# A change to a kernel

A Trainium2 kernel in raw Bass. Each change is traced through the code before it is run; then its result is given, and at the end why.

## The inputs

From the reference program:

~~~python
kernel_name = 'mk_decoder_postln_d1_seqx_r8_6158b8'
~~~

The reference program's inputs, by name, type and shape:

~~~text
x: float32 [32, 64, 128]
ctx_1024: float32 [32, 64, 128]
L0_attn_in_proj_w: float32 [384, 128]
L0_attn_in_proj_b: float32 [384]
L0_attn_out_proj_w: float32 [128, 128]
L0_attn_out_proj_b: float32 [128]
L0_xattn_Wq: float32 [128, 128]
L0_xattn_bq: float32 [128]
L0_xattn_Wk: float32 [128, 128]
L0_xattn_bk: float32 [128]
L0_xattn_Wv: float32 [128, 128]
L0_xattn_bv: float32 [128]
L0_xattn_Wo: float32 [128, 128]
L0_xattn_bo: float32 [128]
L0_ffn_sW1: float32 [1, 128, 512]
L0_ffn_sb1: float32 [1, 512]
L0_ffn_sW2: float32 [1, 512, 128]
L0_ffn_sb2: float32 [1, 128]
L0_ffn_rW1: float32 [15, 128, 256]
L0_ffn_rb1: float32 [15, 256]
L0_ffn_rW2: float32 [15, 256, 128]
L0_ffn_rb2: float32 [15, 128]
L0_ffn_gW: float32 [128, 15]
L0_ffn_gb: float32 [15]
~~~

## The kernel

This version passes the check below. Parts that the changes do not touch are left out, as marked.

~~~python
from contextlib import ExitStack
import concourse.bass as bass
from concourse import mybir
F32 = mybir.dt.float32
I32 = mybir.dt.int32
BF16 = mybir.dt.bfloat16
ALU = mybir.AluOpType
ACT = mybir.ActivationFunctionType
AX_X = mybir.AxisListType.X
P = 128
E = 128
S, B = 32, 64
T = S * B
NG = T // P
NC = 4
D = 8
# ... lines 17 to 23 stand in the diff
C_HG = 128
C_H4 = 132
C_N2 = 136
# ... lines 27 to 31 left out
NE = 15
FE = 256
NX = NE + 2
TOPK = 3
EW = FE + 2 * E + 2
ROOM = T + P
NT = TOPK * T // P + NE
NT += -NT % 4
NB = 8
XW = E + 2
ROWS = NE * ROOM + P
# ... lines 43 to 45 left out
def build(nc, x_t, x_n, ctx_t, w_pack, c_pack, b_col, b_row, e_w, e_b2, g_w, g_b, k_row, dst_rows, out):
# ... lines 47 to 52 left out
    x_srt = nc.dram_tensor("x_srt", [ROWS, XW], F32).ap()
    y_tok = nc.dram_tensor("y_tok", [NT * P + TOPK * T, E], F32).ap()
    with ExitStack() as ctx:
        def sb(name, shape, dt=F32):
            return ctx.enter_context(nc.sbuf_tensor(name, shape, dt))
        def sem(name):
            return ctx.enter_context(nc.semaphore(name))
        psum = ctx.enter_context(nc.psum_tensor("psum", [P, 8 * 512], F32))
        bank = [psum[:, 512 * i:512 * i + 512] for i in range(8)]
# ... lines 62 to 88 left out
        kv = sb("kv", [P, 2, NP, E])
        vx = sb("vx", [P, NP, 8, 2, 16])
# ... lines 91 to 93 left out
        res2 = sb("res2", [P, 2, 4, E])
# ... lines 95 to 99 left out
        gw = sb("gw", [P, NE])
        gb = sb("gb", [P, NE])
        kr = sb("kr", [P, K_END])
        dst = sb("dst", [P, NG * TOPK + NT], I32)
        tri = sb("tri", [P, P], BF16)
        ones = sb("ones", [P, P], BF16)
# ... lines 106 to 109 left out
        carry = sb("carry", [P, NC + 1, NE], BF16)
        rank = sb("rank", [P, 4, NE])
        sel = sb("sel", [P, 4 * TOPK, NE])
        idx = sb("idx", [P, NT], I32)
        slot = sb("slot", [P, NG * TOPK], mybir.dt.uint32)
        cnt = sb("cnt", [P, NE])
# ... lines 116 to 125 left out
        oh = sb("oh", [P, 4, TOPK, NE])
        gates = sb("gates", [P, NG, NE + 1])
# ... lines 128 to 133 left out
        k4_room = k4[:, :, :, :].rearrange("p a b c -> p (a b c)")
        vm_room = vm[:, :, :].rearrange("p b e -> p (b e)")
        orT = qm_room[:, 0:1024].rearrange("p (a b) -> p a b", a=2)
        x1T = xn[:, :, :].rearrange("p (c g) e -> p c (g e)", c=NC)
        km = qm_room[:, 1024:2048].rearrange("p (a h b) -> p a h b", a=2, h=4)
        q4 = qm_room[:, 2048:3072].rearrange("p (a h b) -> p a h b", a=2, h=4)
        ut = qm_room[:, 3072:3584].rearrange("p (a b) -> p a b", a=2)
        on = qm_room[:, 3584:4096].rearrange("p (a b) -> p a b", a=2)
        e2 = k4_room[:, 0:3072].rearrange("p (a b) -> p a b", a=3)
        orow = vm_room[:, NG * TOPK * XW:NG * TOPK * XW + 8 * E].rearrange("p (g e) -> p g e", e=E)
        pay = vm_room[:, 0:NG * TOPK * XW].rearrange("p (g k e) -> p g k e", g=NG, k=TOPK)
        x2 = pay[:, :, 0, 0:E]
        qn = res2
        acc = xT[:, :].rearrange("p (g e) -> p g e", e=E)
# ... lines 148 to 152 left out
        x2T = ctxT
        gT = kv_room[0:NE + 1, 3072:4096].rearrange("p (a b) -> p a b", a=2)
        xn_room = xn[:, :, :].rearrange("p g e -> p (g e)")
        hb = xn_room[:, 0:2048].rearrange("p (a b c) -> p a b c", a=2, b=2)
        big = k4_room[0:1, 3072:3072 + NT * NE]
        stage = kv_room[:, 0:5 * EW].rearrange("p (a b) -> p a b", a=5)
        xin = k4_room[:, 0:NB * XW].rearrange("p (a b) -> p a b", a=NB)
        o = NB * XW
        xinT = k4_room[:, o:o + 2 * P].rearrange("p (a b) -> p a b", a=2)
        o += 2 * P
        hl = k4_room[:, o:o + 4 * P].rearrange("p (a f b) -> p a f b", a=2, f=2)
        o += 4 * P
        yl = k4_room[:, o:o + NB * E].rearrange("p (a b) -> p a b", a=NB)
        ident = cst[:, C_ID:C_ID + P]
        m_n2 = cst[:, C_N2:C_N2 + 2]
        m_h2 = cst[:, C_H2:C_H2 + 2]
        m_hg = cst[:, C_HG:C_HG + 4]
        m_h4 = cst[:, C_H4:C_H4 + 4]
# ... lines 171 to 179 left out
        s_vn = sem("s_vn")
# ... lines 181 to 204 left out
        s_x2T = sem("s_x2T")
        s_lg = sem("s_lg")
        s_lgs = sem("s_lgs")
# ... lines 208 to 211 left out
        s_slot = sem("s_slot")
        s_pay = sem("s_pay")
        s_scat = sem("s_scat")
        s_cnt = sem("s_cnt")
# ... lines 216 to 232 left out
        s_gT = sem("s_gT")
        s_acc = sem("s_acc")
# ... lines 235 to 250 left out
        s_cqp = sem("s_cqp")
        s_cq = sem("s_cq")
        s_cqst = [sem(f"s_cqst{c}") for c in range(NC)]
# ... lines 254 to 259 stand in the diff
        s_ex2 = sem("s_ex2")
        s_recip2 = sem("s_recip2")
        s_pn2 = sem("s_pn2")
# ... lines 263 to 265 left out
        s_on = sem("s_on")
# ... lines 267 to 269 left out
        s_orT = sem("s_orT")
        s_y2 = sem("s_y2")
        s_xb2 = sem("s_xb2")
        s_ln2 = sem("s_ln2")
# ... lines 274 to 285 left out
        def _(sp):
# ... lines 287 to 292 left out
            for c in range(NC):
                sp.wait_ge(s_vn, c + 1)
# ... lines 295 to 341 left out
            for i in range(NP + 1):
                if i < NP:
                    sp.wait_ge(s_on, i + 1)
# ... lines 345 to 348 left out
                if i >= 1:
# ... lines 350 to 352 left out
                    sp.dma_start(orow[:, (i - 1) % 8, :], by_row(o_scr)[:, i - 1, :]).then_inc(s_orl[(i - 1) // 4], 16)
            sp.wait_ge(s_rtc, 6)
            sp.dma_start(x_srt[NE * ROOM:ROWS, :], pad[:, :]).then_inc(s_fill, 16)
            sp.wait_ge(s_ends, 1)
            for e in range(0, NE, 4):
# ... lines 358 to 360 left out
                for j in range(k):
                    sp.dma_start(x_srt[bass.ds(ends_of[j], P), :], pad[:, :]).then_inc(s_fill, 16)
            sp.wait_ge(s_fill, 16 * (NE + 1))
            sp.wait_ge(s_scat, 16 * NG * TOPK)
            sp.wait_ge(s_tab, 1)
            for t in range(NT):
# ... lines 367 to 372 left out
                sp.dma_start(xin[:, t % NB, :], x_srt[bass.ds(row_of[t % 4], P), :]).then_inc(s_xin[t % NB], 16)
# ... lines 374 to 386 left out
        def _(pe):
            pe.wait_ge(s_const, 48)
            def proj_v(c):
                pe.wait_ge(s_xT[c], 16)
                if c >= 2:
                    pe.wait_ge(s_vn, c - 1)
                for j in range(4):
                    g = 4 * c + j
                    mm = pe.matmul(bank[6 + c % 2][:, E * j:E * j + E], xT[:, P * g:P * g + P], w[:, W_V:W_V + E],
                                   start=True, stop=True)
                mm.then_inc(s_vproj, 1)
# ... lines 398 to 411 left out
            def scores(g):
# ... lines 413 to 417 left out
                for b in range(4):
                    o = 128 * j + 32 * b
                    mm = pe.matmul(bank[2 + g % 2][:, 128 * b:128 * b + 128], qm[:, c % 2, 4 * j + b, :],
                                   k4[:, c % 2, :, o:o + 32], start=(b == 0), stop=False, skip_group_check=True)
                mm.then_inc(s_sc, 1)
            def subtract_max(g):
                pe.wait_ge(s_mb, g + 1)
                pe.matmul(bank[2 + g % 2][:, :], neg_id[:, :], mb[:, g % 2, :].unsqueeze(2).broadcast_to([P, 16, 32]),
                          start=False, stop=True, skip_group_check=True).then_inc(s_sub, 1)
            def weighted(g):
# ... lines 428 to 431 left out
                for b in range(4):
                    mm = pe.matmul(bank[4 + g % 2][:, 128 * b:128 * b + 128], vm[:, 4 * g + b, :],
                                   pt[:, g % 2, 128 * b:128 * b + 128], start=True, stop=True)
                mm.then_inc(s_u, 1)
# ... lines 436 to 441 stand in the diff
                for h in range(4):
                    mm = pe.matmul(bank[6 + c % 2][:, E * j:E * j + E], u[:, h, :], wom[:, h, :],
                                   start=(h == 0), stop=(h == 3))
                mm.then_inc(s_y, 1)
            def proj_ctx(c):
# ... lines 447 to 449 left out
                for j in range(4):
                    g = 4 * i + j
                    mm = pe.matmul(bank[0][:, E * j:E * j + E], ctxT[:, P * g:P * g + P],
                                   w[:, (X_K, X_V)[h]:(X_K, X_V)[h] + E], start=True, stop=True)
                mm.then_inc(s_ckp, 1)
            def x1_turned(c):
                pe.wait_ge(s_x1, 4 * c + 4)
                for j in range(4):
                    mm = pe.transpose(bank[6 + c % 2][:, P * j:P * j + P], res[:, c % 2, j, :], ident)
                mm.then_inc(s_x1t, 1)
            def proj_cq(c):
                pe.wait_ge(s_x1T, c + 1)
                for j in range(4):
                    mm = pe.matmul(bank[6 + c % 2][:, E * j:E * j + E], x1T[:, c, P * j:P * j + P],
                                   w[:, X_Q:X_Q + E], start=True, stop=True)
                mm.then_inc(s_cqp, 1)
            pe.wait_ge(s_xT[0], 16)
            proj_q(0)
# ... lines 468 to 474 stand in the diff
                    scores(0)
                if i < NG:
                    subtract_max(i)
# ... lines 478 to 487 left out
                if i in CTX_STEPS:
                    proj_ctx(CTX_STEPS.index(i))
# ... lines 490 to 494 left out
                    proj_cq(i // 4 - 2)
            def kq_turned(p):
                pe.wait_ge(s_kvl[p // 4], 256)
# ... lines 498 to 507 stand in the diff
                    for n in range(2):
                        o = 256 * (h % 2)
                        mm = pe.matmul(bank[2 * (p % 2) + h // 2][64 * n:64 * n + 64, o:o + 256],
                                       km[:, p % 2, h, 64 * n:64 * n + 64], q4[:, p % 2, :, 64 * n:64 * n + 64],
                                       start=(h % 2 == 0), stop=False, skip_group_check=True)
                mm.then_inc(s_sc2, 1)
            def subtract_max2(p):
                pe.wait_ge(s_m2, p + 1)
                for k in range(2):
                    mm = pe.matmul(bank[2 * (p % 2) + k], neg_id[:, :], m2[:, p % 2, :].unsqueeze(1).broadcast_to([P, 8, B]),
                                   start=False, stop=True, skip_group_check=True)
                mm.then_inc(s_sub2, 1)
            def weighted2(p):
# ... lines 521 to 523 left out
                    pe.wait_ge(s_ot, p)
                for j in range(8):
                    mm = pe.matmul(bank[6][32 * (j % 4):32 * (j % 4) + 32, 128 * (j // 4):128 * (j // 4) + 128],
# ... lines 527 to 537 stand in the diff
                pe.wait_ge(s_ot, p + 1)
                if p >= 1:
                    pe.wait_ge(s_on, p)
                for j in range(2):
                    for h in range(2):
                        o = P * j + B * h
                        mm = pe.matmul(bank[7][0:64, P * j:P * j + P], ut[:, p % 2, o:o + B], id_h2[:, h, :],
                                       start=(h == 0), stop=(h == 1))
# ... lines 546 to 593 stand in the diff
                if k >= 2:
                    pe.wait_ge(s_ge, 2 * (k - 1))
                for a in range(2):
                    pe.matmul(bank[2 * (k % 2) + a], ew[:, NE + h, P * a:P * a + P], x2T[:, 512 * c:512 * c + 512],
                              start=True, stop=True).then_inc(s_h, 1)
            def shared_out(c, j):
# ... lines 600 to 608 stand in the diff
                                  ew[:, NE + k % 2, FE + E * a:FE + E * a + E], start=(k % 2 == 0 and a == 0), stop=False)
                mm = pe.matmul(o, gT[:, c % 2, P * j:P * j + P], b2[:, :], start=False, stop=True)
                if j == 3:
                    mm.then_inc(s_ye, 1)
# ... lines 613 to 621 left out
            for i in range(STEPS2):
                if 3 <= i < NP + 3:
                    weighted2(i - 3)
                if i < NP:
                    subtract_max2(i)
                if i + 2 < NP:
                    kq_turned(i + 2)
                if i + 1 < NP:
                    scores2(i + 1)
                if i >= 4:
                    o_by_token(i - 4)
# ... lines 633 to 672 stand in the diff
                shared_in(k)
            for j in range(4):
                shared_out(NC - 1, j)
            def tile_turned(t):
# ... lines 677 to 679 left out
                pe.transpose(bank[t % 2][:, 0:P], xin[:, t % NB, 0:E], ident).then_inc(s_xit, 1)
            def tile_in(t):
# ... lines 682 to 685 left out
                for a in range(2):
                    mm = pe.matmul(bank[2 + t % 2][:, P * a:P * a + P], stage[:, t % 5, P * a:P * a + P],
                                   xinT[:, t % 2, :], start=True, stop=True)
                mm.then_inc(s_hl, 1)
            def tile_out(t):
# ... lines 691 to 693 left out
                for a in range(2):
                    mm = pe.matmul(bank[6 + t % 2][:, 0:E], hl[:, t % 2, a, :],
                                   stage[:, t % 5, FE + E * a:FE + E * a + E], start=(a == 0), stop=(a == 1))
                mm.then_inc(s_yo, 1)
# ... lines 698 to 706 left out
        def _(act):
# ... lines 708 to 710 left out
            act.dma_start(gw[:, :], g_w).then_inc(s_small, 16)
# ... lines 712 to 715 left out
            def q_masked(c):
# ... lines 717 to 719 left out
                for h in range(4):
                    a = act.activation(qm[:, c % 2, :, 32 * h:32 * h + 32],
                                       bank[0][:, :].rearrange("p (b s) -> p b s", s=S), ACT.Identity,
                                       bias=bqm[:, h:h + 1], scale=m_hg[:, h:h + 1])
                a.then_inc(s_qm, 1)
            def k_masked(c):
# ... lines 726 to 728 left out
                for h in range(4):
                    a = act.activation(k4[:, c % 2, h, :], bank[1][:, :], ACT.Identity, bias=bkm[:, h:h + 1],
                                       scale=m_h4[:, h:h + 1])
                a.then_inc(s_k4, 1)
            def exps(g):
# ... lines 734 to 736 left out
                act.activation(ex[:, g % 3, :], bank[2 + g % 2][:, :], ACT.Exp, scale=SCALE1).then_inc(s_ex, 1)
# ... lines 738 to 744 left out
            act.mul(neg_id[:, :], ident, -1.0).then_inc(s_prep, 1)
# ... lines 746 to 748 left out
            for c in range(2):
                act.wait_ge(s_vproj, 2 * c + 1)
                act.copy(vn[:, 8 * c:8 * c + 4, :].rearrange("p g e -> p (g e)"), bank[6][:, :]).then_inc(s_vn, 1)
                act.wait_ge(s_vproj, 2 * c + 2)
                act.copy(vn[:, 8 * c + 4:8 * c + 8, :].rearrange("p g e -> p (g e)"), bank[7][:, :]).then_inc(s_vn, 1)
            def x1T_out(c):
                act.wait_ge(s_x1t, c + 1)
                act.copy(x1T[:, c, :], bank[6 + c % 2]).then_inc(s_x1T, 1)
# ... lines 757 to 766 left out
                    x1T_out(i // 4 - 2)
            def k_masked2(p):
                act.wait_ge(s_kqt, p + 1)
# ... lines 770 to 778 stand in the diff
                if p >= 3:
                    act.wait_ge(s_pv2, p - 2)
                act.activation(e2[:, p % 3, :], psum[:, 1024 * (p % 2):1024 * (p % 2) + 1024], ACT.Exp,
                               scale=SCALE2).then_inc(s_ex2, 1)
            def u2_out(p):
# ... lines 784 to 786 left out
                act.copy(ut[:, p % 2, :], bank[6][:, 0:256]).then_inc(s_ot, 1)
            def on_out(p):
                act.wait_ge(s_ont, p + 1)
                if p >= 2:
                    act.wait_ge(s_ost[p % 2], 32 * (p // 2))
                act.copy(on[0:64, p % 2, :].rearrange("t (n j c) -> t j n c", n=2, j=8),
# ... lines 793 to 799 stand in the diff
            def payload(c):
                act.wait_ge(s_x2, 4 * c + 4)
                for k in range(1, TOPK):
                    act.copy(pay[:, 4 * c:4 * c + 4, k, 0:E], x2[:, 4 * c:4 * c + 4, :]).then_inc(s_pay, 1)
            def orT_out(c):
# ... lines 805 to 811 stand in the diff
                    if k >= 2 and a == 0:
                        act.wait_ge(s_ye, k // 2)
                    act.activation(hb[:, k % 2, a, :], bank[2 * (k % 2) + a], ACT.Gelu,
                                   bias=ew[:, NE + k % 2, EW - 2 + a:EW - 1 + a]).then_inc(s_ge, 1)
            k_masked2(0)
            k_masked2(1)
            for i in range(STEPS2):
                if 3 <= i < NP + 3:
                    u2_out(i - 3)
                if i < NP:
                    exps2(i)
                if i + 2 < NP:
# ... lines 824 to 826 left out
                if i - 2 in TURN[:2]:
                    x2T_out(TURN.index(i - 2))
                    exp_logits(TURN.index(i - 2))
                if i - 3 in TURN[:2]:
                    payload(TURN.index(i - 3))
# ... lines 832 to 850 stand in the diff
                if i < NT:
                    t = i
# ... lines 853 to 859 left out
                if i >= 1:
# ... lines 861 to 864 left out
                    act.activation(yl[:, t % NB, :], bank[6 + t % 2][:, 0:E], ACT.Copy,
                                   scale=xin[:, t % NB, E:E + 1]).then_inc(s_yl, 1)
        @block.vector
        def _(dve):
            dve.memset(vm[:, 0:B // 2, :].rearrange("p b e -> p (b e)"), 0.0).then_inc(s_zero_d, 1)
            dve.wait_ge(s_const, 48)
            dve.tensor_scalar(bqm[:, :], m_hg, bcol[:, 0:1], None, ALU.mult)
            dve.tensor_scalar(bkm[:, :], m_h4, bcol[:, 1:2], None, ALU.mult).then_inc(s_prep, 1)
            for h in range(4):
                ins = dve.tensor_scalar(wom[:, h, :], w[:, W_O:W_O + E], m_h4[:, h:h + 1], None, ALU.mult)
            ins.then_inc(s_prep, 1)
            def ctx_out(c):
# ... lines 877 to 879 left out
                dve.tensor_tensor(kv[:, h, 4 * i:4 * i + 4, :],
                                  bank[0].rearrange("p (g e) -> p g e", e=E),
                                  brow[:, r:r + E].unsqueeze(1).broadcast_to([P, 4, E]), ALU.add).then_inc(s_ck, 1)
# ... lines 883 to 918 left out
            def ln1_apply(c):
                dve.wait_ge(s_rstd, 2 * (c + 1))
                for j in range(4):
                    dve.tensor_scalar(res[:, c % 2, j, :], res[:, c % 2, j, :], mv[:, c % 2, j, 0:1],
                                      rstd[:, c % 2, j:j + 1], ALU.subtract, ALU.mult).then_inc(s_x1, 1)
            def cq_out(c):
# ... lines 925 to 927 left out
                dve.tensor_tensor(qn[:, c % 2, :, :], bank[6 + c % 2].rearrange("p (g e) -> p g e", e=E),
                                  brow[:, R_XQ:R_XQ + E].unsqueeze(1).broadcast_to([P, 4, E]), ALU.add).then_inc(s_cq, 1)
            dve.wait_ge(s_brow, 16)
            for i in range(STEPS1):
# ... lines 932 to 939 left out
                if i in CTX_STEPS:
                    ctx_out(CTX_STEPS.index(i))
                if i >= 8 and i % 4 == 0 and i // 4 - 2 < NC:
                    ln1_stats(i // 4 - 2)
                if i >= 9 and i % 4 == 1 and i // 4 - 2 < NC:
# ... lines 945 to 950 stand in the diff
                    dve.wait_ge(s_sub2, p - 1)
                with nc.allow_low_precision(reason="any shift near the maximum serves the softmax"):
# ... lines 953 to 963 left out
            def ln2_stats(c):
                dve.wait_ge(s_y2, c + 1)
# ... lines 966 to 972 stand in the diff
                    ins = dve.bn_stats(bst2[:, c % 2, j, :], res2[:, c % 2, j, :])
                ins.then_inc(s_ln2, 1)
                dve.wait_ge(s_ln2, 3 * (c + 1) - 1)
                for j in range(4):
                    ins = dve.bn_aggr(mv2[:, c % 2, j, :], bst2[:, c % 2, j, :])
                ins.then_inc(s_ln2, 1)
            def ln2_apply(c):
                dve.wait_ge(s_rstd2, 2 * (c + 1))
                for j in range(4):
                    dve.tensor_scalar(x2[:, 4 * c + j, :], res2[:, c % 2, j, :], mv2[:, c % 2, j, 0:1],
                                      rstd2[:, c % 2, j:j + 1], ALU.subtract, ALU.mult).then_inc(s_x2, 1)
            step = [0]
            def routed(ins):
                step[0] += 1
                ins.then_inc(s_rt, 1)
                dve.wait_ge(s_rt, step[0])
# ... lines 989 to 995 stand in the diff
                dve.wait_ge(s_lgs, 3 * c + 2)
                dve.tensor_tensor(lc, lc, lmax[:, 4 * c:4 * c + 4].unsqueeze(2).broadcast_to([P, 4, NE]),
                                  ALU.subtract).then_inc(s_lgs, 1)
            def route_top(c):
                lc = lg[:, 0:4, :]
                lsc = lsum[:, 4 * c:4 * c + 4]
                dve.wait_ge(s_lge, c + 1)
                routed(dve.tensor_reduce(lsc, lc, AX_X, ALU.add))
                routed(dve.reciprocal(lsc, lsc))
                routed(dve.tensor_tensor(lc, lc, lsc.unsqueeze(2).broadcast_to([P, 4, NE]), ALU.mult))
                for g in range(4 * c, 4 * c + 4):
                    ins = dve.max(top[:, g % 4, :], lg[:, g % 4, :])
                routed(ins)
                for g in range(4 * c, 4 * c + 4):
                    ins = dve.max_index(topi[:, g % 4, :], top[:, g % 4, :], lg[:, g % 4, :])
                routed(ins)
                o4 = oh[:, :, :, :]
                routed(dve.tensor_tensor(o4, kr[:, K_IOTA:K_IOTA + NE].unsqueeze(1).unsqueeze(1).broadcast_to([P, 4, TOPK, NE]),
                                         topi[:, :, 0:TOPK].unsqueeze(3).broadcast_to([P, 4, TOPK, NE]), ALU.is_equal))
                with nc.allow_low_precision(reason="zeros and ones"):
                    routed(dve.tensor_reduce(msk[:, 4 * c:4 * c + 4, :], o4.rearrange("p g k e -> p g e k"), AX_X, ALU.add))
                with nc.allow_low_precision(reason="small whole numbers"):
                    routed(dve.tensor_reduce(mskf[:, :], msk[:, 4 * c:4 * c + 4, :].rearrange("p g e -> p e g"), AX_X, ALU.add))
                    dve.tensor_tensor(carry[:, c + 1, :], carry[:, c, :], mskf[:, :], ALU.add).then_inc(s_msk, 1)
            def route_slots(c):
                o4 = oh[:, 0:4, :, :]
# ... lines 1022 to 1028 stand in the diff
                                         rank[:, :, :].unsqueeze(2).broadcast_to([P, 4, TOPK, NE]), ALU.mult))
                dve.tensor_copy(pay[:, 4 * c:4 * c + 4, :, E], top[:, 0:4, 0:TOPK]).then_inc(s_slot, 1)
                with nc.allow_low_precision(reason="whole numbers below 2**24"):
                    dve.tensor_reduce(slot[:, 12 * c:12 * c + 12], sel[:, :, :], AX_X, ALU.add).then_inc(s_slot, 1)
                routed(dve.tensor_tensor(o4, o4, top[:, :, 0:TOPK].unsqueeze(3).broadcast_to([P, 4, TOPK, NE]), ALU.mult))
                dve.tensor_reduce(gates[:, 4 * c:4 * c + 4, 0:NE], o4.rearrange("p g k e -> p g e k"),
                                  AX_X, ALU.add).then_inc(s_gates, 1)
            for h in range(2):
                ins = dve.tensor_scalar(id_h2[:, h, :], ident, m_h2[:, h:h + 1], None, ALU.mult)
            ins.then_inc(s_rtc, 1)
            dve.tensor_copy(tri[:, :], cst[:, C_TRI:C_TRI + P]).then_inc(s_rtc, 1)
            dve.memset(ones[:, :], 1.0).then_inc(s_rtc, 1)
            dve.memset(gates[:, :, NE:NE + 1], 1.0)
            dve.memset(carry[:, 0, :], 0.0).then_inc(s_rtc, 1)
# ... lines 1043 to 1045 left out
            dve.tensor_copy(pay[:, :, :, E + 1].bitcast(I32),
                            dst[:, 0:NG * TOPK].rearrange("p (g k) -> p g k", k=TOPK)).then_inc(s_rtc, 1)
            dve.wait_ge(s_rtc, 6)
            def gates_out(c):
# ... lines 1050 to 1093 stand in the diff
            gates_out(3)
            NJ = T // P
            routed(dve.tensor_tensor(big[:, 0:NE * NJ].rearrange("p (e j) -> p e j", j=NJ),
                                     cnt[0:1, :].unsqueeze(2).broadcast_to([1, NE, NJ]),
                                     kr[0:1, K_J:K_J + NJ].unsqueeze(1).broadcast_to([1, NE, NJ]), ALU.is_gt))
            routed(dve.tensor_reduce(nt[0:1, :], big[:, 0:NE * NJ].rearrange("p (e j) -> p e j", j=NJ), AX_X, ALU.add))
            routed(dve.tensor_tensor(big[:, 0:NE * NE].rearrange("p (e j) -> p e j", j=NE),
                                     nt[0:1, :].unsqueeze(1).broadcast_to([1, NE, NE]),
                                     kr[0:1, K_L:K_END].rearrange("p (e j) -> p e j", j=NE), ALU.mult))
            routed(dve.tensor_reduce(cnt[0:1, :], big[:, 0:NE * NE].rearrange("p (e j) -> p e j", j=NE), AX_X, ALU.add))
            big_te = big[:, 0:NT * NE].rearrange("p (t e) -> p t e", e=NE)
            routed(dve.tensor_tensor(big_te, cnt[0:1, :].unsqueeze(1).broadcast_to([1, NT, NE]),
                                     kr[0:1, K_T:K_T + NT].unsqueeze(2).broadcast_to([1, NT, NE]), ALU.is_le))
            routed(dve.tensor_reduce(te[0:1, :], big_te, AX_X, ALU.add))
            routed(dve.tensor_tensor(big_te, big_te, nt[0:1, :].unsqueeze(1).broadcast_to([1, NT, NE]), ALU.mult))
            routed(dve.tensor_reduce(tprev[0:1, :], big_te, AX_X, ALU.add))
            routed(dve.scalar_tensor_tensor(out=tprev[0:1, :], in0=tprev[0:1, :], scalar=-float(P),
                                            in1=kr[0:1, K_TP:K_TP + NT], op0=ALU.mult, op1=ALU.add))
            routed(dve.scalar_tensor_tensor(out=tprev[0:1, :], in0=te[0:1, :], scalar=float(ROOM),
                                            in1=tprev[0:1, :], op0=ALU.mult, op1=ALU.add))
            routed(dve.tensor_scalar(tprev[0:1, :], tprev[0:1, :], float(NE * ROOM), None, ALU.min))
            routed(dve.tensor_copy(t_row[:, :], tprev[0:1, :]))
            dve.tensor_copy(t_expert[:, :], te[0:1, :]).then_inc(s_tab, 1)
            shared_result(3)
            dve.wait_ge(s_tab, 1)
            for i in range(-2, NT):
                if i >= 0 and i % 4 == 0:
                    for t in range(i, i + 4):
                        dve.wait_ge(s_xin[t % NB], 16 * (t // NB + 1))
                    dve.tensor_tensor(idx[:, i:i + 4], xin[:, i % NB:i % NB + 4, E + 1].bitcast(I32),
                                      dst[:, NG * TOPK + i:NG * TOPK + i + 4], ALU.max).then_inc(s_idx, 1)
# ... lines 1125 to 1130 left out
                if i + 2 < NT:
# ... lines 1132 to 1137 left out
                    dve.tensor_copy(stage[:, t % 5, :],
                                    ew[:, bass.ds(expert_of[t % 4], 1), :].rearrange("p a b -> p (a b)")).then_inc(s_stage, 1)
            for c in range(NC + 1):
                if c < NC:
                    a = acc[:, 4 * c:4 * c + 4, :]
                    dve.wait_ge(s_ytl[c], 16 * TOPK)
                    for k in range(TOPK):
                        dve.tensor_tensor(a, a, routed_y[k][:, 4 * c:4 * c + 4, :], ALU.add).then_inc(s_sum3, 1)
                        dve.wait_ge(s_sum3, TOPK * c + k + 1)
# ... lines 1147 to 1153 left out
                if c >= 1:
                    dve.wait_ge(s_rstd3, 2 * c)
                    for j in range(4):
                        g = 4 * (c - 1) + j
                        ins = dve.tensor_scalar(acc[:, g, :], acc[:, g, :], mv3[:, g, 0:1], rstd3[:, g:g + 1],
                                                ALU.subtract, ALU.mult)
                    ins.then_inc(s_fin, 1)
        @block.gpsimd
        def _(pool):
# ... lines 1163 to 1166 left out
            pool.tensor_tensor(xn[:, :, :], xn[:, :, :],
                               brow[:, R_BO:R_BO + E].unsqueeze(1).broadcast_to([P, NG, E]), ALU.add).then_inc(s_xb, 1)
            def normalise(g):
                pool.wait_ge(s_recip, 2 * (g + 1))
                pool.tensor_tensor(ex[:, g % 3, :].rearrange("p (a t) -> p a t", t=S),
                                   ex[:, g % 3, :].rearrange("p (a t) -> p a t", t=S),
                                   rs[:, g % 2, :].unsqueeze(2).broadcast_to([P, 16, S]), ALU.mult).then_inc(s_pn, 1)
# ... lines 1174 to 1178 left out
            def v_apart(p):
                pool.wait_ge(s_kvl[p // 4], 256)
                pool.tensor_tensor(vx[:, p, :, :, :],
                                   kv[:, 1, p, :].rearrange("p (j c) -> p j c", j=8).unsqueeze(2).broadcast_to([P, 8, 2, 16]),
                                   m_n2.unsqueeze(1).unsqueeze(3).broadcast_to([P, 8, 2, 16]), ALU.mult).then_inc(s_vx, 1)
# ... lines 1184 to 1187 left out
            def normalise2(p):
                pool.wait_ge(s_recip2, 2 * (p + 1))
                pool.tensor_tensor(e2[:, p % 3, :].rearrange("p (h t) -> p h t", t=B),
                                   e2[:, p % 3, :].rearrange("p (h t) -> p h t", t=B),
                                   r2[:, p % 2, :].unsqueeze(1).broadcast_to([P, 16, B]), ALU.mult).then_inc(s_pn2, 1)
            def x1_biased(c):
                pool.wait_ge(s_x1l[c], 16)
                pool.tensor_tensor(x1[:, 4 * c:4 * c + 4, :], x1[:, 4 * c:4 * c + 4, :],
                                   brow[:, R_XO:R_XO + E].unsqueeze(1).broadcast_to([P, 4, E]), ALU.add).then_inc(s_xb2, 1)
            def rsqrt2(c):
                pool.wait_ge(s_ln2, 3 * (c + 1))
                pool.tensor_scalar(rstd2[:, c % 2, :], mv2[:, c % 2, :, 1], EPS, None, ALU.add).then_inc(s_rstd2, 1)
                pool.wait_ge(s_rstd2, 2 * (c + 1) - 1)
                pool.tensor_tensor(rstd2[:, c % 2, :], rstd2[:, c % 2, :], half[:, :], ALU.pow).then_inc(s_rstd2, 1)
# ... lines 1202 to 1209 left out
                    x1_out(i - 10)
            rsqrt1(NC - 1)
            for g in range(NG - 6, NG):
# ... lines 1213 to 1226 stand in the diff
                if i <= NP:
# ... lines 1228 to 1238 stand in the diff
                pool.indirect_dma_start(out=y_tok, out_offset=bass.IndirectOffsetOnAxis(
                    ap=idx[:, t:t + 1].bitcast(mybir.dt.uint32), axis=0),
                    in_=yl[:, t % NB, :], in_offset=None).then_inc(s_ysc[t % NB], 16)
# ... lines 1242 to 1246 left out
def layout(inputs):
# ... lines 1248 to 1257 left out
    a["w_pack"] = np.concatenate([w_in, f("L0_attn_out_proj_w").T, f("L0_xattn_Wq"), f("L0_xattn_Wk"),
                                  f("L0_xattn_Wv"), f("L0_xattn_Wo")], axis=1)
    a["c_pack"] = np.concatenate(
# ... lines 1261 to 1263 left out
        axis=1).astype(np.float32)
    bi = f("L0_attn_in_proj_b")
    a["b_col"] = np.stack([bi[0:E], bi[E:2 * E], bi[2 * E:3 * E], bi[0:E]], axis=1)
# ... lines 1267 to 1272 left out
    a["e_w"] = np.concatenate([w1, w2, b1], axis=2)
# ... lines 1274 to 1279 left out
    rows = NT * P + np.arange(TOPK)[None, None, :] * T + P * np.arange(NG)[None, :, None] + p[:, None, None]
    a["dst_rows"] = np.concatenate([rows.reshape(P, NG * TOPK), P * t[None, :] + p[:, None]], axis=1).astype(np.int32)
# ... lines 1282 to 1294 left out
~~~

## The check

Each version is built for the chip and then run in the instruction-level simulator with its race detector on. The run must end, and the outputs must be finite and agree with the reference within bounds. A version can fail by a data race, a semaphore race, a deadlock, NaN or inf, wrong values, a read of memory that it has not written, or a refusal by the build. The simulator fills memory that was never written with NaN and refuses most reads of bytes that still belong to an earlier tile.

## Change 1, to the kernel above

~~~diff
--- before.py
+++ after.py
@@ -17,7 +17,7 @@
 NP = NG
 STEPS1 = NG + 8
 STEPS2 = NP + 3
-TURN = (11, 15, 17)
+TURN = (10, 14)
 EPS = 1e-5
 W_Q, W_K, W_V, W_O, X_Q, X_K, X_V, X_O = (i * E for i in range(8))
 C_ID = 0
@@ -254,6 +254,7 @@
         s_cql = [sem(f"s_cql{p}") for p in range(NP // 2)]
         s_kqt = sem("s_kqt")
         s_km = sem("s_km")
+        s_q4 = sem("s_q4")
         s_sc2 = sem("s_sc2")
         s_m2 = sem("s_m2")
         s_sub2 = sem("s_sub2")
@@ -436,6 +437,8 @@
             def out_proj(g):
                 c, j = g // 4, g % 4
                 pe.wait_ge(s_us, g + 1)
+                if g == 0:
+                    pe.wait_ge(s_vn, NC)
                 if j == 0 and c >= 2:
                     pe.wait_ge(s_cq, c - 1)
                 u = us[:, g % 2, :].rearrange("p (h t) -> p h t", h=4)
@@ -468,7 +471,6 @@
             proj_k(0)
             for c in range(NC):
                 proj_v(c)
-            pe.wait_ge(s_vn, NC)
             pe.wait_ge(s_prep, 3)
             for i in range(STEPS1):
                 if i == 0:
@@ -498,10 +500,12 @@
                 pe.wait_ge(s_cql[p // 2], 64)
                 if p >= 1:
                     pe.wait_ge(s_km, p)
+                    pe.wait_ge(s_q4, p)
                 pe.transpose(bank[4][:, 0:P], kv[:, 0, p, :], ident)
                 pe.transpose(bank[4][:, P:2 * P], qs[:, p, :], ident).then_inc(s_kqt, 1)
             def scores2(p):
                 pe.wait_ge(s_km, p + 1)
+                pe.wait_ge(s_q4, p + 1)
                 if p >= 2:
                     pe.wait_ge(s_ex2, p - 1)
                 for h in range(4):
@@ -527,11 +531,13 @@
                                    vx[:, p, j, :, :].rearrange("p a b -> p (a b)"), e2[:, p % 3, 128 * j:128 * j + 128],
                                    start=True, stop=True)
                 mm.then_inc(s_pv2, 1)
-            bank5_reader = [None]
-            def bank5_free():
-                if bank5_reader[0]:
-                    pe.wait_ge(*bank5_reader[0])
-                    bank5_reader[0] = None
+            chain_reader = {}
+            def chain_bank(c, reader):
+                b = 7 if c == NC - 1 else 5
+                if b in chain_reader:
+                    pe.wait_ge(*chain_reader[b])
+                chain_reader[b] = reader
+                return bank[b]
             def o_by_token(p):
                 if p == 0:
                     pe.wait_ge(s_rtc, 6)
@@ -546,48 +552,44 @@
                 mm.then_inc(s_ont, 1)
             def orow_turned(c):
                 pe.wait_ge(s_orl[c], 64)
-                bank5_free()
-                for j in range(4):
-                    mm = pe.transpose(bank[5][:, P * j:P * j + P], orow[:, (4 * c + j) % 8, :], ident)
+                bk = chain_bank(c, (s_orT, c + 1))
+                for j in range(4):
+                    mm = pe.transpose(bk[:, P * j:P * j + P], orow[:, (4 * c + j) % 8, :], ident)
                 mm.then_inc(s_ort, 1)
             def out_proj2(c):
-                pe.wait_ge(s_orT, c + 1)
-                for j in range(4):
-                    mm = pe.matmul(bank[5][:, E * j:E * j + E], orT[:, c % 2, P * j:P * j + P], w[:, X_O:X_O + E],
+                bk = chain_bank(c, (s_ln2, 3 * c + 1))
+                for j in range(4):
+                    mm = pe.matmul(bk[:, E * j:E * j + E], orT[:, c % 2, P * j:P * j + P], w[:, X_O:X_O + E],
                                    start=True, stop=True)
                 mm.then_inc(s_y2, 1)
-                bank5_reader[0] = (s_ln2, 3 * c + 1)
             def x2_turned(c):
                 pe.wait_ge(s_x2, 4 * c + 4)
-                bank5_free()
-                for j in range(4):
-                    mm = pe.transpose(bank[5][:, P * j:P * j + P], x2[:, 4 * c + j, :], ident)
+                bk = chain_bank(c, (s_x2T, c + 1))
+                for j in range(4):
+                    mm = pe.transpose(bk[:, P * j:P * j + P], x2[:, 4 * c + j, :], ident)
                 mm.then_inc(s_x2t, 1)
-                bank5_reader[0] = (s_x2T, c + 1)
             def logits(c):
-                bank5_free()
+                bk = chain_bank(c, (s_lgs, 3 * c + 1))
                 for j in range(4):
                     g = 4 * c + j
-                    mm = pe.matmul(bank[5][:, 16 * j:16 * j + NE], x2T[:, P * g:P * g + P], gw[:, :], start=True, stop=True)
+                    mm = pe.matmul(bk[:, 16 * j:16 * j + NE], x2T[:, P * g:P * g + P], gw[:, :], start=True, stop=True)
                 mm.then_inc(s_lg, 1)
-                bank5_reader[0] = (s_lgs, 3 * c + 1)
             def ranks(c):
                 pe.wait_ge(s_msk, c + 1)
-                bank5_free()
-                for j in range(4):
-                    o = bank[5][:, 16 * j:16 * j + NE]
+                bk = chain_bank(c, (s_slot, 3 * c + 1))
+                for j in range(4):
+                    o = bk[:, 16 * j:16 * j + NE]
                     pe.matmul(o, tri[:, :], msk[:, 4 * c + j, :], start=True, stop=False)
                     for i in range(j):
                         pe.matmul(o, ones[:, :], msk[:, 4 * c + i, :], start=False, stop=False)
                     mm = pe.matmul(o, ones[:, :], carry[:, c, :], start=False, stop=True)
                 mm.then_inc(s_pre, 1)
-                bank5_reader[0] = (s_slot, 3 * c + 1)
             def gates_turned(c):
                 pe.wait_ge(s_gates, c + 1)
-                if c >= 1:
-                    pe.wait_ge(s_gT, c)
-                for j in range(4):
-                    mm = pe.transpose(bank[6][0:NE + 1, P * j:P * j + P], gates[:, 4 * c + j, :], ident)
+                if c >= 2:
+                    pe.wait_ge(s_acc, c - 1)
+                for j in range(4):
+                    mm = pe.transpose(bank[4 + 2 * (c % 2)][0:NE + 1, P * j:P * j + P], gates[:, 4 * c + j, :], ident)
                 mm.then_inc(s_gt, 1)
             def shared_in(k):
                 c, h = k // 2, k % 2
@@ -600,9 +602,7 @@
                 if j == 0:
                     pe.wait_ge(s_ge, 4 * c + 4)
                     pe.wait_ge(s_gT, c + 1)
-                    if c >= 2:
-                        pe.wait_ge(s_acc, c - 1)
-                o = bank[(4, 7)[c % 2]][:, E * j:E * j + E]
+                o = bank[4 + 2 * (c % 2)][:, E * j:E * j + E]
                 for k in range(2 * c, 2 * c + 2):
                     for a in range(2):
                         pe.matmul(o, hb[:, k % 2, a, P * j:P * j + P],
@@ -633,40 +633,46 @@
                 if i - 2 in TURN[:2]:
                     x2_turned(TURN.index(i - 2))
                     logits(TURN.index(i - 2))
-                if i - 3 in TURN[:2]:
-                    ranks(TURN.index(i - 3))
+                if i - 3 == TURN[0]:
+                    ranks(0)
                 if i in TURN:
                     orow_turned(TURN.index(i))
                     out_proj2(TURN.index(i))
+            def shared_outs(c, js):
+                for j in js:
+                    shared_out(c, j)
             o_by_token(NP - 1)
-            x2_turned(2)
+            ranks(1)
+            orow_turned(2)
             pe.wait_ge(s_ex2, NP)
+            pe.wait_ge(s_km, NP)
+            pe.wait_ge(s_q4, NP)
             pe.wait_ge(s_ot, NP)
             gates_turned(0)
             pe.wait_ge(s_ffw, 16)
             shared_in(0)
-            logits(2)
+            out_proj2(2)
             shared_in(1)
-            for j in range(4):
-                shared_out(0, j)
-            ranks(2)
+            shared_outs(0, range(4))
+            x2_turned(2)
+            pe.wait_ge(s_on, NP)
             orow_turned(3)
             shared_in(2)
+            logits(2)
             out_proj2(3)
             gates_turned(1)
             shared_in(3)
-            pe.wait_ge(s_on, NP)
-            for j in range(4):
-                shared_out(1, j)
+            shared_outs(1, range(2))
+            ranks(2)
             x2_turned(3)
+            shared_outs(1, range(2, 4))
+            logits(3)
             gates_turned(2)
             shared_in(4)
-            logits(3)
             shared_in(5)
-            for j in range(3):
-                shared_out(2, j)
+            shared_outs(2, range(3))
             ranks(3)
-            pe.matmul(bank[5][:, 64:64 + NE], ones[:, :], carry[:, NC, :], start=True, stop=True).then_inc(s_cnt, 1)
+            pe.matmul(bank[7][:, 64:64 + NE], ones[:, :], carry[:, NC, :], start=True, stop=True).then_inc(s_cnt, 1)
             shared_out(2, 3)
             gates_turned(NC - 1)
             for k in (6, 7):
@@ -770,9 +776,7 @@
                 if p >= 2:
                     act.wait_ge(s_sc2, p - 1)
                 for h in range(4):
-                    act.activation(km[:, p % 2, h, :], bank[4][:, 0:P], ACT.Copy, scale=m_hg[:, h:h + 1])
-                for h in range(4):
-                    a = act.activation(q4[:, p % 2, h, :], bank[4][:, P:2 * P], ACT.Copy, scale=m_h4[:, h:h + 1])
+                    a = act.activation(km[:, p % 2, h, :], bank[4][:, 0:P], ACT.Copy, scale=m_hg[:, h:h + 1])
                 a.then_inc(s_km, 1)
             def exps2(p):
                 act.wait_ge(s_sub2, p + 1)
@@ -793,7 +797,7 @@
                          bank[7][0:64, 0:256].rearrange("t (j n c) -> t j n c", n=2, j=8)).then_inc(s_on, 1)
             def x2T_out(c):
                 act.wait_ge(s_x2t, c + 1)
-                act.copy(x2T[:, 512 * c:512 * c + 512], bank[5]).then_inc(s_x2T, 1)
+                act.copy(x2T[:, 512 * c:512 * c + 512], bank[7 if c == NC - 1 else 5]).then_inc(s_x2T, 1)
             def exp_logits(c):
                 act.wait_ge(s_lgs, 3 * c + 3)
                 act.activation(lg[:, :, :], lg[:, :, :], ACT.Exp).then_inc(s_lge, 1)
@@ -805,7 +809,7 @@
                 act.wait_ge(s_ort, c + 1)
                 if c >= 2:
                     act.wait_ge(s_y2, c - 1)
-                act.copy(orT[:, c % 2, :], bank[5]).then_inc(s_orT, 1)
+                act.copy(orT[:, c % 2, :], bank[7 if c == NC - 1 else 5]).then_inc(s_orT, 1)
             def shared_gelu(k):
                 for a in range(2):
                     act.wait_ge(s_h, 2 * k + a + 1)
@@ -832,19 +836,20 @@
                 if i in TURN:
                     orT_out(TURN.index(i))
             on_out(NP - 1)
+            orT_out(2)
+            shared_gelu(0)
+            shared_gelu(1)
             x2T_out(2)
-            shared_gelu(0)
-            exp_logits(2)
-            shared_gelu(1)
-            payload(2)
             orT_out(3)
             shared_gelu(2)
+            exp_logits(2)
+            payload(2)
             shared_gelu(3)
             x2T_out(3)
+            exp_logits(3)
+            payload(3)
             shared_gelu(4)
-            exp_logits(3)
             shared_gelu(5)
-            payload(3)
             shared_gelu(6)
             shared_gelu(7)
             for i in range(NT + 1):
@@ -945,6 +950,12 @@
                     ln1_apply(i // 4 - 2)
                 if i >= 11 and i % 4 == 3:
                     cq_out(i // 4 - 2)
+            def q_masked2(p):
+                dve.wait_ge(s_kqt, p + 1)
+                if p >= 2:
+                    dve.wait_ge(s_sc2, p - 1)
+                dve.tensor_tensor(q4[:, p % 2, :, :], bank[4][:, P:2 * P].unsqueeze(1).broadcast_to([P, 4, P]),
+                                  m_h4.unsqueeze(2).broadcast_to([P, 4, P]), ALU.mult).then_inc(s_q4, 1)
             def head_max(p):
                 dve.wait_ge(s_sc2, p + 1)
                 if p >= 2:
@@ -966,7 +977,7 @@
                 dve.wait_ge(s_xb2, c + 1)
                 if c >= 2:
                     dve.wait_ge(s_x2, 4 * (c - 1))
-                dve.tensor_tensor(res2[:, c % 2, :, :].rearrange("p g e -> p (g e)"), bank[5],
+                dve.tensor_tensor(res2[:, c % 2, :, :].rearrange("p g e -> p (g e)"), bank[7 if c == NC - 1 else 5],
                                   x1[:, 4 * c:4 * c + 4, :].rearrange("p g e -> p (g e)"), ALU.add).then_inc(s_ln2, 1)
                 dve.wait_ge(s_ln2, 3 * (c + 1) - 2)
                 for j in range(4):
@@ -989,7 +1000,7 @@
             def route_logits(c):
                 lc = lg[:, 0:4, :]
                 dve.wait_ge(s_lg, c + 1)
-                dve.tensor_tensor(lc, bank[5][:, 0:64].rearrange("p (g e) -> p g e", e=16)[:, :, 0:NE],
+                dve.tensor_tensor(lc, bank[7 if c == NC - 1 else 5][:, 0:64].rearrange("p (g e) -> p g e", e=16)[:, :, 0:NE],
                                   gb[:, :].unsqueeze(1).broadcast_to([P, 4, NE]), ALU.add).then_inc(s_lgs, 1)
                 dve.wait_ge(s_lgs, 3 * c + 1)
                 dve.tensor_reduce(lmax[:, 4 * c:4 * c + 4], lc, AX_X, ALU.max).then_inc(s_lgs, 1)
@@ -1022,7 +1033,7 @@
                 dve.wait_ge(s_pre, c + 1)
                 if c == NC - 1:
                     dve.wait_ge(s_cnt, 1)
-                dve.tensor_tensor(rank[:, :, :], bank[5][:, 0:64].rearrange("p (g e) -> p g e", e=16)[:, :, 0:NE],
+                dve.tensor_tensor(rank[:, :, :], bank[7 if c == NC - 1 else 5][:, 0:64].rearrange("p (g e) -> p g e", e=16)[:, :, 0:NE],
                                   kr[:, K_BASE:K_BASE + NE].unsqueeze(1).broadcast_to([P, 4, NE]), ALU.add).then_inc(s_slot, 1)
                 dve.wait_ge(s_slot, 3 * c + 1)
                 routed(dve.tensor_tensor(sel[:, :, :].rearrange("p (g k) e -> p g k e", k=TOPK), o4,
@@ -1050,44 +1061,52 @@
                 dve.wait_ge(s_gt, c + 1)
                 if c >= 2:
                     dve.wait_ge(s_ye, c - 1)
-                dve.tensor_copy(gT[:, c % 2, :], bank[6][0:NE + 1, :]).then_inc(s_gT, 1)
+                dve.tensor_copy(gT[:, c % 2, :], bank[4 + 2 * (c % 2)][0:NE + 1, :]).then_inc(s_gT, 1)
             def shared_result(c):
                 dve.wait_ge(s_ye, c + 1)
                 dve.scalar_tensor_tensor(out=acc[:, 4 * c:4 * c + 4, :],
                                          in0=x2[:, 4 * c:4 * c + 4, :], scalar=2.0,
-                                         in1=bank[(4, 7)[c % 2]].rearrange("p (g e) -> p g e", e=E),
+                                         in1=bank[4 + 2 * (c % 2)].rearrange("p (g e) -> p g e", e=E),
                                          op0=ALU.mult, op1=ALU.add).then_inc(s_acc, 1)
             for i in range(STEPS2):
                 if i == 0:
+                    q_masked2(0)
+                    q_masked2(1)
                     head_max(0)
                 if 1 <= i < NP + 1:
                     head_sum(i - 1)
                 if i + 1 < NP:
                     head_max(i + 1)
+                if i + 2 < NP:
+                    q_masked2(i + 2)
                 if i - 1 in TURN:
                     ln2_apply(TURN.index(i - 1))
                 if i - 2 in TURN[:2]:
                     route_logits(TURN.index(i - 2))
-                if i - 3 in TURN[:2]:
-                    route_top(TURN.index(i - 3))
-                    route_slots(TURN.index(i - 3))
+                if i - 3 == TURN[0]:
+                    route_top(0)
+                    route_slots(0)
                 if i in TURN:
                     ln2_stats(TURN.index(i))
+            route_top(1)
+            route_slots(1)
             gates_out(0)
+            ln2_stats(2)
+            ln2_apply(2)
+            shared_result(0)
             route_logits(2)
+            ln2_stats(3)
             route_top(2)
+            ln2_apply(3)
+            gates_out(1)
             route_slots(2)
-            shared_result(0)
-            ln2_stats(3)
-            gates_out(1)
-            ln2_apply(3)
+            route_logits(3)
+            route_top(3)
             shared_result(1)
             gates_out(2)
-            route_logits(3)
-            route_top(3)
             route_slots(3)
             dve.wait_ge(s_cnt, 1)
-            routed(dve.tensor_copy(cnt[:, :], bank[5][:, 64:64 + NE]))
+            routed(dve.tensor_copy(cnt[:, :], bank[7][:, 64:64 + NE]))
             routed(dve.tensor_tensor(rank[:, 0, :], cnt[:, :], kr[:, K_BASE:K_BASE + NE], ALU.add))
             dve.tensor_copy(ends[:, :], rank[:, 0, :]).then_inc(s_ends, 1)
             shared_result(2)
@@ -1213,14 +1232,14 @@
                 x1_out(g)
             for p in range(NG - 2, NP):
                 v_apart(p)
-            def scatter(c):
-                pool.wait_ge(s_slot, 3 * c + 3)
-                pool.wait_ge(s_pay, 2 * c + 2)
-                for g in range(4 * c, 4 * c + 4):
-                    for k in range(TOPK):
-                        pool.indirect_dma_start(out=x_srt, out_offset=bass.IndirectOffsetOnAxis(
-                            ap=slot[:, TOPK * g + k:TOPK * g + k + 1], axis=0),
-                            in_=pay[:, g, k, :], in_offset=None).then_inc(s_scat, 16)
+            def scatter(first, count):
+                for n in range(first, first + count):
+                    g, k = n // TOPK, n % TOPK
+                    if n % 12 == 0 or n == first:
+                        pool.wait_ge(s_slot, 3 * (g // 4) + 3)
+                        pool.wait_ge(s_pay, 2 * (g // 4) + 2)
+                    pool.indirect_dma_start(out=x_srt, out_offset=bass.IndirectOffsetOnAxis(
+                        ap=slot[:, n:n + 1], axis=0), in_=pay[:, g, k, :], in_offset=None).then_inc(s_scat, 16)
             for c in range(NC):
                 x1_biased(c)
             for i in range(1, STEPS2):
@@ -1228,11 +1247,14 @@
                     normalise2(i - 1)
                 if i in TURN:
                     rsqrt2(TURN.index(i))
-            scatter(0)
-            scatter(1)
+                if i >= TURN[0] + 4:
+                    scatter(2 * (i - TURN[0] - 4), 2)
+            done = 2 * (STEPS2 - TURN[0] - 4)
+            scatter(done, 16 - done)
+            rsqrt2(2)
+            scatter(16, 8)
             rsqrt2(3)
-            scatter(2)
-            scatter(3)
+            scatter(24, 24)
             for t in range(NT):
                 pool.wait_ge(s_yl, t + 1)
                 pool.wait_ge(s_idx, t // 4 + 1)
~~~

### Trace

1. Hunks in order.
- TURN becomes (10, 14); STEPS2 stays 19, NP 16.
- New semaphore s_q4.
- `out_proj(0)` takes over the wait s_vn >= NC, which leaves the place before the phase 1 loop.
- `kq_turned` and `scores2` gain s_q4 waits.
- `chain_bank` replaces `bank5_free`: bank 5 for c = 0..2, bank 7 for c = 3, with the stored reader waited on.
- `gates_turned`, `gates_out`, `shared_out` and `shared_result` use bank 4 (even c) or 6 (odd c).
- The PE tail, ACT tail and DVE tail are reordered; the count matmul goes to bank 7.
- `k_masked2` drops q4; DVE's `q_masked2` writes it from bank 4.
- `scatter(first, count)` is spread over the Pool loop.

2. The s_vn move. proj_v(2) and proj_v(3) fill banks 6 and 7, and ACT copies them out with s_vn. The next printed writer of those banks is `out_proj`, then `x1_turned` and `proj_cq`. `if g == 0: pe.wait_ge(s_vn, NC)` comes before out_proj's first write, so both banks are free. proj_v itself still waits c - 1. The ACT copies wait only on s_vproj, which no step of the loop delays, so no cycle arises.

3. q4 on DVE. `bank[4][:, P:2 * P]` broadcast to [P,4,P] is the only PSUM input; m_h4 is SBUF; the output is q4 in SBUF. Legal, and the value per head is the same product. RAW: s_kqt >= p+1. WAR on q4[p%2]: s_sc2 >= p-1 means scores2(p-2) is done. Reader: scores2 waits s_q4 >= p+1. Bank 4 reuse: kq_turned(p) waits s_km >= p and s_q4 >= p. The old qm contents under q4 were read by earlier PE matmuls, before the transposes that raise s_kqt.

4. Loop order with q_masked2. DVE at i = 0 does q_masked2(0), (1), then head_max(0). For a middle trip i = 8: PE kq_turned(10) needs s_q4 >= 10, that is q_masked2(9), at DVE step 7; scores2(9) needs s_q4 >= 10, the same. DVE step 8 then does head_max(9) (scores2(9), PE step 8) and q_masked2(10) (kq_turned(10), PE step 8). Last: q_masked2(15) at step 13. No cycle. The prologue in lines 613 to 621 is left out; kq_turned(1) needs only q_masked2(0), which DVE issues first.

5. Do ACT and DVE meet in bank 4? k_masked2(p) reads columns 0:128 and q_masked2(p) columns 128:256, both after the same s_kqt, and no wait orders them against each other. No bytes overlap and neither writes PSUM. The Trainium skill's page on PSUM says ScalarE and VectorE reads of one bank and quadrant collide on silicon, reads included. So by the chip rule this is a real hazard. Whether the simulator's detector takes two disjoint reads as a bank conflict is not shown by the code; the suspicion stays open as the main risk.

6. chain_bank, bank 5. orow(0) stores (orT,1); out_proj2(0) waits it, stores (ln2,1); x2_turned(0) waits it, stores (x2T,1); logits(0) waits that; ranks(0) waits lgs 1; orow(1) waits slot 1; out_proj2(1) orT 2; x2_turned(1) ln2 4; logits(1) x2T 2; ranks(1) lgs 4; orow(2) slot 4; out_proj2(2) orT 3; x2_turned(2) ln2 7; logits(2) x2T 3; ranks(2) lgs 7. The dropped explicit s_orT wait is thus replaced. Bank 7: orow(3) has no stored reader, but `pe.wait_ge(s_on, NP)` stands just before it, so on_out(15) has finished reading. Then out_proj2(3) orT 4, x2_turned(3) ln2 10, logits(3) x2T 4, ranks(3) lgs 10. All five readers (x2T_out, orT_out, ln2_stats, route_logits, route_slots) pick `7 if c == NC - 1 else 5`; the count copy reads bank 7 too, and route_slots(3) waits s_cnt before reading beside it.

7. Banks 4 and 6. gates_turned(0) in bank 4 follows s_km 16 and s_q4 16. gates_turned(1) in bank 6 follows s_ot 16. shared_out waits s_gT >= c+1, so the copy to gT is done. gates_turned(2) waits s_acc 1, gates_turned(3) s_acc 2: the same-parity shared_result. Each j of shared_out closes its group before the next start, so interleaving ranks(2) or ranks(3), in other banks, harms no has_written bits. gT[c%2]: gates_out(2) waits s_ye 1.

8. Is bank 6 free for tile_out(0), since shared_result(3) now reads 6 and not 7? Lines 691 to 693 are left out. DVE issues the stage copies after shared_result(3); stage is what tile_in reads and hl feeds tile_out. VectorE is strict FIFO by the skill, with a drain per op, and the printed chain passes through DVE after that read. No fault is shown.

9. Loop steps with the new TURN. i = 10: PE orow(0) needs rows 0..3, whose o_by_token calls are at steps 4..7; row 3's load follows o_by_token(4), step 8. ln2_stats(0) DVE 10, rsqrt2(0) Pool 10, ln2_apply(0) DVE 11, x2_turned/logits PE 12, route_logits DVE 12, exp_logits ACT 12, route_top(0) DVE 13, ranks(0) PE 13, payload(0) ACT 13. i = 14 repeats for c = 1, except that route_top(1) and ranks(1) come after the loop: row 7's load follows o_by_token(8), PE step 12. logits(1) at 16, payload(1) at 17.

10. Tail by hand. DVE route_top(1) raises s_msk 2, PE ranks(1), DVE route_slots(1), PE orow(2), gates_turned(0), shared_in(0). ACT orT_out(2) frees out_proj2(2); gelu 0 and 1 plus gates_out(0) free shared_out(0). DVE ln2_stats(2), Pool rsqrt2(2), ln2_apply(2) free x2_turned(2). ACT x2T_out(2), PE orow(3), shared_in(2), logits(2); ACT orT_out(3) frees out_proj2(3). DVE shared_result(0), route_logits(2), ln2_stats(3); ACT gelu(2), exp_logits(2), then DVE route_top(2), ln2_apply(3), gates_out(1). PE gates_turned(1), shared_in(3); ACT gelu(3); shared_out(1) starts with s_ge 8, s_gT 2. ranks(2), x2_turned(3), then ACT x2T_out(3), PE logits(3). DVE route_slots(2), route_logits(3), ACT exp_logits(3), DVE route_top(3), shared_result(1) (s_ye 2), gates_out(2) after gates_turned(2). shared_out(2), ranks(3), count, route_slots(3). No cycle.

11. Shared buffers under that order. lg: route_logits(3) follows route_top(2). top and oh: route_slots(2) precedes route_top(3). res2: ln2_stats(2), (3) wait s_x2 4, 8. hb: gelu(2) waits s_ye 1, gelu(4) s_ye 2. x2T: shared_in(4) follows logits(2), which waited s_x2T 3; shared_in(6) follows logits(3).

12. Pool. i = 14..18 sends n = 0..9; done = 2 * 5 = 10; then 10..15, 16..23, 24..47: 48 in all, matching 16 * NG * TOPK. Chunk waits fall at n = 0, 12, 24, 36 and at each first. scatter(10, 6) needs route_slots(1), which needs nothing from rsqrt2(2), so Pool reaches rsqrt2(2). At i = 14, rsqrt2(1) precedes the first scatter and s_slot 3 comes from DVE step 13.

13. Weighing. Every removed wait has a replacement and all counts meet. The riskiest new access is the DVE read of bank 4 beside the ACT read; its bytes are closed against PE by the s_km and s_q4 waits, but its bank is shared unordered. As two disjoint reads it most likely goes unflagged. The forecast is a pass, with a bank conflict as the alternative.

Verdict before the run: it passes the check (chance of passing: 75 in 100).

### Result

The version failed with a data race.

~~~text
PsumBankConflict: PSUM bank conflict (core 0): Activation READ(psum) and the earlier DVE READ(psum) both use PSUM bank 4, partitions 0-31, and nothing orders them: the earlier instruction is DVE instruction #144 and engine Activation is only synchronized with DVE instructions through #135.
Prior Instruction I-4902 : DVE TensorTensor wait:S[s_kqt]>=1 out=[dt.float32@qm_set+2048:[[4096, 128], [1, 512]]] in=[dt.float32@psum_set+2176:[[4096, 128], [0, 4], [1, 128]], dt.float32@cst_set+132:[[268, 128], [1, 4], [0, 128]]] op=AluOpType.mult  update:S[s_q4]++1
Current Instruction I-3865 : ACT Activation wait:S[s_kqt]>=1 out=[dt.float32@qm_set+1024:[[4096, 128], [1, 128]]] in=[dt.float32@psum_set+2048:[[4096, 128], [1, 128]], 0, dt.float32@cst_set+128:[[268, 128], [1, 1]], 0] func=ActivationFunctionType.Copy 
~~~

## Trying a fix

Step 5 found this and left it open. DVE I-4902 is `q_masked2(0)`, ACT I-3865 is `k_masked2(0)`; both wait only for `s_kqt` >= 1 and read bank 4, so disjoint columns do not excuse them. A repair must order each pair.

~~~diff
--- before.py
+++ after.py
@@ -952,5 +952,5 @@
                     cq_out(i // 4 - 2)
             def q_masked2(p):
-                dve.wait_ge(s_kqt, p + 1)
+                dve.wait_ge(s_km, p + 1)
                 if p >= 2:
                     dve.wait_ge(s_sc2, p - 1)
~~~

`k_masked2(p)` raises `s_km` on its last bank 4 read, so `q_masked2(p)` follows it and, through it, the transposes. `kq_turned(p + 1)` already waits for `s_q4`, which holds ACT's next read back. The new risk is a cycle: DVE step i now needs ACT's mask of pair i + 2, likely in the left-out lines of the same step, whose inputs come from earlier DVE steps. What remains is a fault hidden in the reordered tail. Chance of passing: 80 in 100.

The patched version passed the check.

The run confirms that making `q_masked2` wait for `s_km` removes the conflict, and that the order deadlocks nothing; the patched version was not run on a chip. It cures the fault and keeps `q4` on DVE. It gives up the overlap of the two masking reads. "A repair must order each pair" is too strong: separate banks would also do. The forecast guessed at left-out ACT lines. The printed code shows no second place to mend.

## Why change 1 failed

The Trainium skill's PSUM page decides the case: two engines may not access one bank and quadrant together, reads and disjoint columns included. The check's conflict report agrees.

Before the change ACT made both reads of bank 4, for `km` and for `q4`, so its own queue kept them apart, and `s_km` held the PE back from the next transposes.

A chip would be harmed if the reads overlap: the page measured PSUM_COLLISION and wrong data for a ScalarE read against a VectorE read. This kernel was not run on one.

The trace in hindsight. Step 5 found the exact pair and wrote that "no wait orders them against each other", but left the matter open. Step 13 then assumed that "As two disjoint reads it most likely goes unflagged". Nothing supported that. The PSUM page counts reads against reads as collisions, and the check runs with its race detector on, so step 5 was enough to forecast a failure.

The trace named no second fault.

To carry over. When a change moves one of two reads of a PSUM bank to another engine, check that a wait orders the two engines on that bank and quadrant, even when both only read and their columns are disjoint.
